# Loading the key down- and up-projection weights in two halves, with the first fold group on the tensor engine waiting half by half

A Trainium2 kernel in raw Bass, reviewed for correctness before it was run.

## The reference

~~~python
import numpy as np
import jax
import jax.numpy as jnp
def _softmax(x, axis=-1):
    return jax.nn.softmax(x, axis=axis)
def _gelu(x):
    return jax.nn.gelu(x, approximate=True)
def _silu(x):
    return jax.nn.silu(x)
def _sigmoid(x):
    return jax.nn.sigmoid(x)
def _layernorm(x, axis=-1, eps=1e-05):
    m = jnp.mean(x, axis=axis, keepdims=True)
    v = jnp.var(x, axis=axis, keepdims=True)
    return (x - m) / jnp.sqrt(v + eps)
def _scatter_add(tgt, idx, src, axis=0):
    return tgt.at[idx].add(src)
def _segment_sum(src, seg, n):
    return jax.ops.segment_sum(src, seg, n)
kernel_name = 'mk_adaln_attn_ffn_d1_seqx_r8_3db5d1'
def setup_inputs(seed: int=0):
    np.random.seed(seed)
    _w = jnp.asarray
    def _rec_inputs():
        import jax
        import jax.numpy as jnp
        _rk = jax.random.key(seed)
        x = -7.109e-05 + 0.9999 * jax.random.normal(jax.random.fold_in(_rk, 1), (128, 32, 512), jnp.float32)
        _lenS = 32 - jax.random.randint(jax.random.fold_in(_rk, 7), (128,), 0, max(1, 32 // 4) + 1, jnp.int32)
        _lenS2 = 32 - jax.random.randint(jax.random.fold_in(_rk, 8), (128,), 0, max(1, 32 // 4) + 1, jnp.int32)
        itok_B_0_15 = jax.random.randint(jax.random.fold_in(_rk, 11), (128,), 0, 16, jnp.int32)
        itok_B_78_3631 = jax.random.randint(jax.random.fold_in(_rk, 12), (128,), 78, 454, jnp.int32)
        return (x, itok_B_0_15, itok_B_78_3631)
    x, itok_B_0_15, itok_B_78_3631 = _rec_inputs()
    def _L0_cond_setup():
        import jax, jax.numpy as jnp
        import numpy as np
        B, C, T = (64, 32, 512)
        S, D = (16, 32)
        key = jax.random.key(seed)
        k1, k2, k3 = jax.random.split(key, 3)
        x = jax.random.normal(k1, (B, C, T), dtype=jnp.float32)
        condition = jax.random.randint(k2, (B,), 0, S, dtype=jnp.int64)
        bound = float(np.sqrt(6.0 / C))
        weights = jax.random.uniform(k3, (S, C, D), dtype=jnp.float32, minval=-bound, maxval=bound)
        return {'x': x, 'condition': condition, 'weights': weights}
    _L0_cond_all = _L0_cond_setup()
    _L0_cond_in = {k: v for k, v in _L0_cond_all.items() if k in ('weights',)}
    del _L0_cond_all
    def _L0_attn_setup():
        import jax, jax.numpy as jnp
        import numpy as np
        HIDDEN = 512
        N_HEADS = 32
        KV_HEADS = 8
        HEAD_DIM = 128
        LOW_RANK = 64
        TOP_K_ROPE = 32
        ROPE_THETA = 10000.0
        B, S = (2, 256)
        GROUPS = N_HEADS // KV_HEADS
        _half = HEAD_DIM // 2
        _m = np.ones(_half, dtype=bool)
        _m[:TOP_K_ROPE] = False
        _m = np.concatenate([_m, _m])
        NOPE_MASK = np.tile(_m, KV_HEADS)
        ROPE_IDX = jnp.asarray(np.where(~NOPE_MASK)[0])
        NOPE_IDX = jnp.asarray(np.where(NOPE_MASK)[0])
        R_DIM = int((~NOPE_MASK).sum())
        C_DIM = LOW_RANK * KV_HEADS
        def _rope_tables(seq_len, dtype):
            inv_freq = 1.0 / ROPE_THETA ** (np.arange(0, HEAD_DIM, 2, dtype=np.float32) / HEAD_DIM)
            pos = np.arange(seq_len, dtype=np.float32)
            freqs = np.outer(pos, inv_freq)
            emb = np.concatenate([freqs, freqs], axis=-1)
            return (jnp.asarray(np.cos(emb), dtype), jnp.asarray(np.sin(emb), dtype))
        def _rotate_half(x):
            x1, x2 = (x[..., :HEAD_DIM // 2], x[..., HEAD_DIM // 2:])
            return jnp.concatenate([-x2, x1], axis=-1)
        key = jax.random.key(seed)
        ks = jax.random.split(key, 7)
        s = 0.02
        return {'hidden_states': jax.random.normal(ks[0], (B, S, HIDDEN), jnp.float32), 'Wq': jax.random.normal(ks[1], (N_HEADS * HEAD_DIM, HIDDEN), jnp.float32) * s, 'Wkr': jax.random.normal(ks[2], (R_DIM, HIDDEN), jnp.float32) * s, 'Wdk': jax.random.normal(ks[3], (C_DIM, HIDDEN), jnp.float32) * s, 'Wupk': jax.random.normal(ks[4], (KV_HEADS * HEAD_DIM - R_DIM, C_DIM), jnp.float32) * s, 'Wupv': jax.random.normal(ks[5], (KV_HEADS * HEAD_DIM, C_DIM), jnp.float32) * s, 'Wo': jax.random.normal(ks[6], (HIDDEN, N_HEADS * HEAD_DIM), jnp.float32) * s}
    _L0_attn_all = _L0_attn_setup()
    _L0_attn_in = {k: v for k, v in _L0_attn_all.items() if k in ('Wq', 'Wkr', 'Wdk', 'Wupk', 'Wupv', 'Wo')}
    del _L0_attn_all
    def _L0_cond2_setup():
        import math
        import jax, jax.numpy as jnp
        import numpy as np
        B, H, N, L = (16, 32, 64, 512)
        DT_MIN, DT_MAX = (0.001, 0.1)
        def _get_kernel(log_dt, C, log_A_real, A_imag, length):
            dt = jnp.exp(log_dt)
            Cc = C[..., 0] + 1j * C[..., 1]
            A = -jnp.exp(log_A_real) + 1j * A_imag
            dtA = A * dt[:, None]
            Ct = Cc * (jnp.exp(dtA) - 1.0) / A
            P = dtA[:, :, None] * jnp.arange(length, dtype=jnp.float32)
            K = 2.0 * jnp.einsum('hn,hnl->hl', Ct, jnp.exp(P)).real
            return K
        key = jax.random.key(seed)
        ks = jax.random.split(key, 5)
        u = jax.random.normal(ks[0], (B, H, L), dtype=jnp.float32)
        log_dt = jax.random.uniform(ks[1], (H,), dtype=jnp.float32) * (math.log(DT_MAX) - math.log(DT_MIN)) + math.log(DT_MIN)
        C = jax.random.normal(ks[2], (H, N, 2), dtype=jnp.float32)
        log_A_real = jnp.log(0.5 * jnp.ones((H, N), dtype=jnp.float32))
        A_imag = math.pi * jnp.broadcast_to(jnp.arange(N, dtype=jnp.float32), (H, N))
        D = jax.random.normal(ks[3], (H,), dtype=jnp.float32)
        length = jax.random.randint(ks[4], (B,), 1, L + 1, dtype=jnp.int32)
        return {'u': u, 'log_dt': log_dt, 'C': C, 'log_A_real': log_A_real, 'A_imag': A_imag, 'D': D, 'length': length}
    _L0_cond2_all = _L0_cond2_setup()
    _L0_cond2_in = {k: v for k, v in _L0_cond2_all.items() if k in ('log_dt', 'C', 'log_A_real', 'A_imag', 'D')}
    del _L0_cond2_all
    def _L0_ffn_setup():
        import jax, jax.numpy as jnp
        import numpy as np
        NUM_EXPERTS = 8
        RANK = 32
        ALPHA = 16.0
        TOP_K = 2
        TEMPERATURE = 1.0
        GAMMA = 0.5
        SOFT_TOPK_TEMP = 0.5
        N_GRAM = 2
        EPS = 1e-06
        key = jax.random.key(seed)
        ks = jax.random.split(key, 6)
        d_in, d_out = (512, 512)
        Bsz, T = (4, 256)
        x = jax.random.normal(ks[0], (Bsz, T, d_in), dtype=jnp.float32)
        W = jax.random.normal(ks[1], (d_out, d_in), dtype=jnp.float32) / np.sqrt(d_in)
        b = jax.random.normal(ks[2], (d_out,), dtype=jnp.float32) * 0.01
        A = jax.random.normal(ks[3], (d_in, RANK), dtype=jnp.float32) / np.sqrt(d_in)
        Bmat = jax.random.normal(ks[4], (RANK, d_out), dtype=jnp.float32) * 0.01
        LiMEs = jax.random.normal(ks[5], (NUM_EXPERTS, RANK), dtype=jnp.float32) * 0.1
        return {'x': x, 'W': W, 'b': b, 'A': A, 'Bmat': Bmat, 'LiMEs': LiMEs}
    _L0_ffn_all = _L0_ffn_setup()
    _L0_ffn_in = {k: v for k, v in _L0_ffn_all.items() if k in ('W', 'b', 'A', 'Bmat', 'LiMEs')}
    del _L0_ffn_all
    return {'x': x, 'itok_B_0_15': itok_B_0_15, 'itok_B_78_3631': itok_B_78_3631, 'L0_cond_weights': _L0_cond_in['weights'], 'L0_attn_Wq': _L0_attn_in['Wq'], 'L0_attn_Wkr': _L0_attn_in['Wkr'], 'L0_attn_Wdk': _L0_attn_in['Wdk'], 'L0_attn_Wupk': _L0_attn_in['Wupk'], 'L0_attn_Wupv': _L0_attn_in['Wupv'], 'L0_attn_Wo': _L0_attn_in['Wo'], 'L0_cond2_log_dt': _L0_cond2_in['log_dt'], 'L0_cond2_C': _L0_cond2_in['C'], 'L0_cond2_log_A_real': _L0_cond2_in['log_A_real'], 'L0_cond2_A_imag': _L0_cond2_in['A_imag'], 'L0_cond2_D': _L0_cond2_in['D'], 'L0_ffn_W': _L0_ffn_in['W'], 'L0_ffn_b': _L0_ffn_in['b'], 'L0_ffn_A': _L0_ffn_in['A'], 'L0_ffn_Bmat': _L0_ffn_in['Bmat'], 'L0_ffn_LiMEs': _L0_ffn_in['LiMEs']}
def reference(x, itok_B_0_15, itok_B_78_3631, L0_cond_weights, L0_attn_Wq, L0_attn_Wkr, L0_attn_Wdk, L0_attn_Wupk, L0_attn_Wupv, L0_attn_Wo, L0_cond2_log_dt, L0_cond2_C, L0_cond2_log_A_real, L0_cond2_A_imag, L0_cond2_D, L0_ffn_W, L0_ffn_b, L0_ffn_A, L0_ffn_Bmat, L0_ffn_LiMEs):
    import jax
    import jax.numpy as jnp
    def _L0_cond_ref(x, condition, weights):
        import jax, jax.numpy as jnp
        import numpy as np
        B, C, T = (64, 32, 512)
        S, D = (16, 32)
        W = weights[condition]
        return jnp.einsum('bct,bcd->bdt', x, W)
    def _L0_attn_ref(hidden_states, Wq, Wkr, Wdk, Wupk, Wupv, Wo):
        import jax, jax.numpy as jnp
        import numpy as np
        HIDDEN = 512
        N_HEADS = 32
        KV_HEADS = 8
        HEAD_DIM = 128
        LOW_RANK = 64
        TOP_K_ROPE = 32
        ROPE_THETA = 10000.0
        B, S = (2, 256)
        GROUPS = N_HEADS // KV_HEADS
        _half = HEAD_DIM // 2
        _m = np.ones(_half, dtype=bool)
        _m[:TOP_K_ROPE] = False
        _m = np.concatenate([_m, _m])
        NOPE_MASK = np.tile(_m, KV_HEADS)
        ROPE_IDX = jnp.asarray(np.where(~NOPE_MASK)[0])
        NOPE_IDX = jnp.asarray(np.where(NOPE_MASK)[0])
        R_DIM = int((~NOPE_MASK).sum())
        C_DIM = LOW_RANK * KV_HEADS
        def _rope_tables(seq_len, dtype):
            inv_freq = 1.0 / ROPE_THETA ** (np.arange(0, HEAD_DIM, 2, dtype=np.float32) / HEAD_DIM)
            pos = np.arange(seq_len, dtype=np.float32)
            freqs = np.outer(pos, inv_freq)
            emb = np.concatenate([freqs, freqs], axis=-1)
            return (jnp.asarray(np.cos(emb), dtype), jnp.asarray(np.sin(emb), dtype))
        def _rotate_half(x):
            x1, x2 = (x[..., :HEAD_DIM // 2], x[..., HEAD_DIM // 2:])
            return jnp.concatenate([-x2, x1], axis=-1)
        bsz, q_len, _ = hidden_states.shape
        dt = hidden_states.dtype
        q = (hidden_states @ Wq.T).reshape(bsz, q_len, N_HEADS, HEAD_DIM).transpose(0, 2, 1, 3)
        k_r0 = hidden_states @ Wkr.T
        key_flat = jnp.zeros((bsz, q_len, KV_HEADS * HEAD_DIM), dt).at[..., ROPE_IDX].set(k_r0)
        k = key_flat.reshape(bsz, q_len, KV_HEADS, HEAD_DIM).transpose(0, 2, 1, 3)
        cos, sin = _rope_tables(q_len, dt)
        cos, sin = (cos[None, None], sin[None, None])
        q = q * cos + _rotate_half(q) * sin
        k = k * cos + _rotate_half(k) * sin
        k_r = k.transpose(0, 2, 1, 3).reshape(bsz, q_len, KV_HEADS * HEAD_DIM)[..., ROPE_IDX]
        c_kv = hidden_states @ Wdk.T
        k_c = c_kv @ Wupk.T
        v = (c_kv @ Wupv.T).reshape(bsz, q_len, KV_HEADS, HEAD_DIM).transpose(0, 2, 1, 3)
        key_full = jnp.zeros((bsz, q_len, KV_HEADS * HEAD_DIM), dt).at[..., NOPE_IDX].set(k_c).at[..., ROPE_IDX].set(k_r)
        k = key_full.reshape(bsz, q_len, KV_HEADS, HEAD_DIM).transpose(0, 2, 1, 3)
        k = jnp.repeat(k, GROUPS, axis=1)
        v = jnp.repeat(v, GROUPS, axis=1)
        scale = 1.0 / jnp.sqrt(jnp.asarray(HEAD_DIM, dt))
        scores = jnp.einsum('bhqd,bhkd->bhqk', q, k) * scale
        causal = jnp.tril(jnp.ones((q_len, q_len), bool))
        scores = jnp.where(causal[None, None], scores, jnp.asarray(-1000000000.0, dt))
        attn = jax.nn.softmax(scores, axis=-1)
        out = jnp.einsum('bhqk,bhkd->bhqd', attn, v)
        out = out.transpose(0, 2, 1, 3).reshape(bsz, q_len, N_HEADS * HEAD_DIM)
        return out @ Wo.T
    def _L0_cond2_ref(u, log_dt, C, log_A_real, A_imag, D, length):
        import math
        import jax, jax.numpy as jnp
        import numpy as np
        B, H, N, L = (16, 32, 64, 512)
        DT_MIN, DT_MAX = (0.001, 0.1)
        def _get_kernel(log_dt, C, log_A_real, A_imag, length):
            dt = jnp.exp(log_dt)
            Cc = C[..., 0] + 1j * C[..., 1]
            A = -jnp.exp(log_A_real) + 1j * A_imag
            dtA = A * dt[:, None]
            Ct = Cc * (jnp.exp(dtA) - 1.0) / A
            P = dtA[:, :, None] * jnp.arange(length, dtype=jnp.float32)
            K = 2.0 * jnp.einsum('hn,hnl->hl', Ct, jnp.exp(P)).real
            return K
        Bq, Hq, Lq = u.shape
        K = _get_kernel(log_dt, C, log_A_real, A_imag, Lq)
        n = 2 * Lq
        kf = jnp.fft.rfft(K, n=n)
        uf = jnp.fft.rfft(u, n=n)
        y = jnp.fft.irfft(uf * kf[None], n=n)[..., :Lq]
        y = y + u * D[:, None]
        mask = (jnp.arange(Lq)[None, :] < length[:, None]).astype(u.dtype)
        return y * mask[:, None, :]
    def _L0_ffn_ref(x, W, b, A, Bmat, LiMEs):
        import jax, jax.numpy as jnp
        import numpy as np
        NUM_EXPERTS = 8
        RANK = 32
        ALPHA = 16.0
        TOP_K = 2
        TEMPERATURE = 1.0
        GAMMA = 0.5
        SOFT_TOPK_TEMP = 0.5
        N_GRAM = 2
        EPS = 1e-06
        Bsz, T, d_in = x.shape
        E = LiMEs.shape[0]
        scaling = ALPHA / RANK
        H = jnp.einsum('btd,od->bto', x, W) + b
        z = jnp.einsum('btd,dr->btr', x, A)
        anchors = jnp.arange(N_GRAM - 1, T, N_GRAM)
        H_slice = H[:, anchors, :E]
        delta_slice = jnp.einsum('bar,er->bae', z[:, anchors], LiMEs)
        H_scale = jnp.maximum(jnp.max(jnp.abs(H_slice)), EPS)
        d_scale = jnp.maximum(jnp.max(jnp.abs(delta_slice)), EPS)
        logits = ((1.0 - GAMMA) * (H_slice / H_scale) + GAMMA * (delta_slice / d_scale)) / TEMPERATURE
        probs = jax.nn.softmax(logits, axis=-1)
        topk_vals, _ = jax.lax.top_k(probs, TOP_K)
        thresh = topk_vals[..., -1:]
        mask = jax.nn.sigmoid((probs - thresh) / SOFT_TOPK_TEMP)
        weights = probs * mask
        weights = weights / (jnp.sum(weights, axis=-1, keepdims=True) + 1e-09)
        weights_full = jnp.repeat(weights, N_GRAM, axis=1)
        p_mix = jnp.einsum('bte,er->btr', weights_full, LiMEs)
        delta = jnp.einsum('btr,ro->bto', z * p_mix, Bmat) * scaling
        return H + delta
    x = x + _L0_attn_ref(_L0_cond_ref(x, itok_B_0_15, L0_cond_weights), L0_attn_Wq, L0_attn_Wkr, L0_attn_Wdk, L0_attn_Wupk, L0_attn_Wupv, L0_attn_Wo)
    x = x + _L0_ffn_ref(_L0_cond2_ref(x, L0_cond2_log_dt, L0_cond2_C, L0_cond2_log_A_real, L0_cond2_A_imag, L0_cond2_D, itok_B_78_3631), L0_ffn_W, L0_ffn_b, L0_ffn_A, L0_ffn_Bmat, L0_ffn_LiMEs)
    return x
_drawn_inputs = setup_inputs
def setup_inputs(seed=0):
    import zlib
    import numpy as np
    out = dict(_drawn_inputs(seed))
    spreads = {'L0_cond2_log_A_real': (-0.6931471824645996, 0.2)}
    factors = {'L0_attn_Wupk': 3.451,
     'L0_ffn_b': 8.0,
     'L0_ffn_A': 8.0,
     'L0_ffn_Bmat': 8.0,
     'L0_ffn_LiMEs': 8.0}
    for name, (base, spread) in spreads.items():
        noise = np.random.default_rng([zlib.crc32(name.encode()), seed]).standard_normal(out[name].shape)
        drawn = base * np.exp(spread * noise) if base else spread * noise
        out[name] = jnp.asarray(drawn.astype(out[name].dtype))
    for name, factor in factors.items():
        out[name] = (out[name] * factor).astype(out[name].dtype)
    return out
~~~

## The kernel before

This version passed the check below.

Parts that the change does not touch are left out, as marked.

~~~python
from contextlib import ExitStack
import math
import numpy as np
import concourse.bass as bass
from concourse import mybir
F32 = mybir.dt.float32
F32R = mybir.dt.float32r
I32 = mybir.dt.int32
ALU = mybir.AluOpType
ACT = mybir.ActivationFunctionType
AX = mybir.AxisListType
P = 128
BATCH, SEQ, DM = 128, 32, 512
TOK = BATCH * SEQ
KB = DM // P
KVH, GRP, HD = 8, 4, 128
CH = 512
BCH = CH // SEQ
QTOK = 1024
NQ = TOK // QTOK
UPQ = KVH * (QTOK // CH)
TPC = CH // P
NST, NSTATE = 16, 64
NE, RANK = 8, 32
NC_, NF_ = 16, 32
NSEC = 5
SECW = [NC_, NC_, NF_, 1, 1]
SECO = [0, NC_, 2 * NC_, 2 * NC_ + NF_, 2 * NC_ + NF_ + 1]
NANG = 2 * NC_ + NF_ + 2
KPAD = P - 1 + DM + 1
SCALE = 1.0 / math.sqrt(HD)
TWO_PI = 2.0 * math.pi
PI_HEAD = 6.28125
PI_MID = float(np.float32(np.round((TWO_PI - PI_HEAD) * 2 ** 22) / 2 ** 22))
PI_TAIL = TWO_PI - PI_HEAD - PI_MID
LN2_HEAD = float(np.float32(np.round(math.log(2.0) * 2 ** 12) / 2 ** 12))
LN2_TAIL = math.log(2.0) - LN2_HEAD
MAGIC = float(1.5 * 2 ** 23)
C_ROPE = 0
C_MASK = C_ROPE + 4 * SEQ
C_ID = C_MASK + SEQ
C_PIDX = C_ID + P
C_LAG = C_PIDX + KB
C_PHASE = C_LAG + NANG
C_W = C_PHASE + 2 * NSEC
def constants():
    c = np.zeros((P, C_W), np.float32)
    inv = 1.0 / 10000.0 ** (np.arange(0, HD, 2, dtype=np.float32) / HD)
    freqs = np.outer(np.arange(SEQ, dtype=np.float32), inv)
    emb = np.concatenate([freqs, freqs], -1)
    cos, sin = np.cos(emb).T, np.sin(emb).T
    sin = np.concatenate([-sin[:64], sin[64:]], 0)
    roped = (np.arange(HD) % 64 < 32)[:, None]
    c[:, 0:SEQ], c[:, SEQ:2 * SEQ] = cos, sin
    c[:, 2 * SEQ:3 * SEQ], c[:, 3 * SEQ:4 * SEQ] = np.where(roped, cos, 1.0), np.where(roped, sin, 0.0)
    pos = np.arange(P) % SEQ
    c[:, C_MASK:C_MASK + SEQ] = np.where(np.arange(SEQ)[None] <= pos[:, None], 0.0, -1e9)
    c[:, C_ID:C_ID + P] = np.eye(P)
    c[:, C_PIDX:C_PIDX + KB] = np.arange(P)[:, None] + P * np.arange(KB)[None]
    coarse, fine = NF_ * np.arange(NC_), np.arange(NF_)
    c[:, C_LAG:C_LAG + NANG] = np.concatenate([coarse, coarse, fine, [0.5, 0.5]])[None]
    im = np.arange(P)[:, None] >= NSTATE
    quarter = np.where(im, 1, 0)
    turns = np.concatenate([quarter + 1, quarter, 1 - quarter, 0 * quarter, 0 * quarter + 1], 1) * 0.25
    c[:, C_PHASE:C_PHASE + NSEC] = turns
    c[:, C_PHASE + NSEC:C_PHASE + 2 * NSEC] = turns * TWO_PI
    return c
NCH = TOK // CH
HQ = GRP * CH
class Shared:
    pass
def shared(nc, ctx):
    def sb(name, shape, dt=F32):
        return ctx.enter_context(nc.sbuf_tensor(name, shape, dt))
    def sem(name):
        return ctx.enter_context(nc.semaphore(name))
    sh = Shared()
    sh.cst = sb("cst", [P, C_W])
    sh.x2 = sb("x2", [P, NCH, KB, CH])
    sh.bdc = sb("bdc", [P, QTOK // P, P])
    sh.lens_i = sb("lens_i", [P, BATCH], I32)
    flat = sh.x2[:].rearrange("p c o t -> p (c o t)")
    sh.xt = flat[:, 0:2 * HQ].rearrange("p (t f) -> p t f", f=DM)
    sh.stage = flat[:, 2 * HQ:3 * HQ].rearrange("p (b j n) -> p b j n", b=2, j=2)
    sh.qT = flat[:, 3 * HQ:4 * HQ].rearrange("p (g t) -> p g t", g=GRP)
    sh.swapped = flat[:, 4 * HQ:4 * HQ + 5 * CH].rearrange("p (i t) -> p i t", i=5)
    sh.kT, sh.vT, sh.sc = (flat[:, 4 * HQ + i * CH:4 * HQ + (i + 1) * CH] for i in (5, 6, 7))
    sh.zrow = flat[0:SEQ, 4 * HQ + 5 * CH:4 * HQ + 5 * CH + P]
    sh.kern = flat[0:NC_, 4 * HQ + 6 * CH:4 * HQ + 8 * CH].rearrange("p (h c) -> p h c", c=NF_)
    sh.acc = sh.x2[:, NCH - 2:, :, :]
    sh.cst_in, sh.len_in = sem("cst_in"), sem("len_in")
    sh.x_in, sh.bdc_in = sem("x_in"), sem("bdc_in")
    sh.stage_in = [sem("stage_in0"), sem("stage_in1")]
    sh.w_lo_done = sem("w_lo_done")
    sh.acc_done = sem("acc_done")
    sh.kpad_out = sem("kpad_out")
    sh.x2_in = sem("x2_in")
    sh.toep_in = [sem(f"toep_in{i}") for i in range(4)]
    return sh
def load_tokens(sp, io, sh, q):
    for i in range(2):
        sp.dma_start(sh.xt[:, 4 * i:4 * i + 4, :],
                     io["x_tok"][bass.ds(q * QTOK + i * 512, 512), :].rearrange("(t p) f -> p t f", p=P))\
          .then_inc(sh.x_in, 16)
def load_cond(sp, scratch, sh, q):
    for b in range(4):
        sp.dma_start(sh.bdc[32 * b:32 * b + 32, :, 32 * b:32 * b + 32],
                     scratch["wg"].rearrange("(t b) (c d) -> b c t d", b=4, c=SEQ)
                     [b, :, bass.ds(q * (QTOK // P), QTOK // P), :]).then_inc(sh.bdc_in, 16)
def load_queries(sp, io, sh, kind, place, head):
    src = io["wqT"].rearrange("(k p) (m n) -> p k m n", p=P, n=GRP * HD)[
        :, 2 * kind:2 * kind + 2, bass.ds(head, 1), :]
    sp.dma_start(sh.stage[:, place % 2, :, :].unsqueeze(2), src).then_inc(sh.stage_in[place % 2], 16)
def load_toeplitz(sp, scratch, sh, dst, s, i):
    base = scratch["kpad"][bass.ds(s, 1), 0:DM]
    src = bass.AP(tensor=base.tensor, offset=base.offset, ap=[[1, P], [1, DM]])
    sp.dma_start(dst, src).then_inc(sh.toep_in[i], 16)
def weights_and_ssm(nc, io, scratch, sh):
    with ExitStack() as ctx:
        def sb(name, shape, dt=F32):
            return ctx.enter_context(nc.sbuf_tensor(name, shape, dt))
        def sem(name):
            return ctx.enter_context(nc.semaphore(name))
        cst = sh.cst
        wdk = sb("a_wdk", [P, KB, DM])
        wupk = sb("a_wupk", [P, KB, DM])
        wupv = sb("a_wupv", [P, KB, KVH * HD])
        wkr = sb("a_wkr", [P, KB, DM])
        wkv = sb("a_wkv", [P, 2, KVH, 2 * HD])
        condi = sb("a_condi", [NST, BATCH], I32)
        condf = sb("a_condf", [NST, BATCH])
        onehot = sb("a_onehot", [NST, BATCH])
        wcond = sb("a_wcond", [NST, SEQ * SEQ])
        wg = sb("a_wg", [P, SEQ * SEQ])
        par = sb("a_par", [P, 5, SEQ])
        dskip = sb("a_dskip", [1, SEQ])
        eab = sb("a_eab", [P, 2, SEQ])
        ek = sb("a_ek", [P, 2, SEQ])
        er_ = sb("a_er", [P, 2, SEQ])
        ei_ = sb("a_ei", [P, 2, SEQ], I32)
        xy = sb("a_xy", [P, 2, SEQ])
        tnh = sb("a_tnh", [P, SEQ])
        mag = sb("a_mag", [P, SEQ, NC_ + NF_])
        ang = sb("a_ang", [P, SEQ, NANG])
        turn = sb("a_turn", [P, SEQ, NANG])
        sn = sb("a_sn", [P, SEQ, NANG])
        tmp = sb("a_tmp", [P, 16, SEQ])
        lft = sb("a_lft", [P, SEQ, NC_])
        lf2 = sb("a_lf2", [P, SEQ, NC_])
        rgt = sb("a_rgt", [P, SEQ, NF_])
        kern, zrow = sh.kern, sh.zrow
        pe = [ctx.enter_context(nc.psum_tensor(f"a_pe{i}", [P, 512], F32)) for i in range(6)]
        pg = ctx.enter_context(nc.psum_tensor("a_pg", [P, 2, 512], F32))
        cst_in, ssm_in, cond_in = sh.cst_in, sem("a_ssm_in"), sem("a_cond_in")
        wdk_in, wupk_in, wupv_in, wkr_in = (sem(f"a_{x}_in") for x in ("wdk", "wupk", "wupv", "wkr"))
        hot = sem("a_hot")
        gathered = sem("a_gathered")
        wg_ready = sem("a_wg_ready")
        folded = sem("a_folded")
        unfolded = sem("a_unfolded")
        roped = sem("a_roped")
        xy_ready, mag_ready = sem("a_xy_ready"), sem("a_mag_ready")
        mags, ang_ready, sines = sem("a_mags"), sem("a_ang_ready"), sem("a_sines")
        factors = sem("a_factors")
        kernel_mm = sem("a_kernel_mm")
        kern_ready = sem("a_kern_ready")
        zeroed = sem("a_zeroed")
        chain = sem("a_chain")
        wg_out = sem("a_wg_out")
        wkv_out = [sem("a_wkv_out0"), sem("a_wkv_out1")]
        block = ctx.enter_context(nc.Block())
        @block.sync
        def _(sp):
            sp.dma_start(cst[:], io["consts"]).then_inc(cst_in, 16)
            sp.dma_start(condi[:], io["cond"].partition_broadcast(NST)).then_inc(cond_in, 16)
            for n, name in ((0, "log_A_real"), (2, "A_imag"), (3, "C_re"), (4, "C_im")):
                for half in range(2):
                    sp.dma_start(par[half * NSTATE:(half + 1) * NSTATE, n, :], io[name]).then_inc(ssm_in, 16)
            sp.dma_start(par[:, 1, :], io["log_dt"].partition_broadcast(P)).then_inc(ssm_in, 16)
            sp.dma_start(dskip[:], io["D"].rearrange("(a h) -> a h", a=1)).then_inc(ssm_in, 16)
            sp.dma_start(wcond[:], io["w_cond"]).then_inc(cond_in, 16)
            sp.dma_start(wdk[:], io["wdk"].rearrange("(c p) n -> p c n", p=P)).then_inc(wdk_in, 16)
            sp.dma_start(wupk[:], io["wupkT"].rearrange("(c p) n -> p c n", p=P)).then_inc(wupk_in, 16)
            sp.dma_start(wupv[:], io["wupvT"].rearrange("(c p) n -> p c n", p=P)).then_inc(wupv_in, 16)
            sp.dma_start(wkr[:], io["wkrT"].rearrange("(c p) n -> p c n", p=P)).then_inc(wkr_in, 16)
            sp.wait_ge(wg_ready, 2)
            sp.dma_start(scratch["wg"], wg[:]).then_inc(wg_out, 16)
            load_tokens(sp, io, sh, 0)
            for kind in range(2):
                sp.wait_ge(sh.w_lo_done, 2 * kind + 1)
                load_queries(sp, io, sh, kind, kind, 0)
            sp.wait_ge(wg_out, 16)
            load_cond(sp, scratch, sh, 0)
            sp.dma_start(sh.lens_i[:], io["length"].partition_broadcast(P)).then_inc(sh.len_in, 16)
            for m in range(KB):
                sp.wait_ge(unfolded, 3 * (m + 1))
                sp.wait_ge(roped, m + 1)
                sp.dma_start(scratch["wkv"][m], wkv[:, m % 2, :, :]).then_inc(wkv_out[m % 2], 16)
            sp.wait_ge(zeroed, 1)
            sp.dma_start(scratch["kpad"][:, 0:P - 1], zrow[:, 0:P - 1]).then_inc(sh.kpad_out, 16)
            sp.wait_ge(kern_ready, 3)
            sp.dma_start(scratch["kpad"][:, P - 1:P - 1 + DM].rearrange("h (a c) -> a h c", c=NF_),
                         kern).then_inc(sh.kpad_out, 16)
            sp.wait_ge(wkv_out[0], 32)
            sp.wait_ge(wkv_out[1], 32)
        @block.gpsimd
        def _(pool):
            pool.memset(sh.stage[:, 0, 0, 0:1], 0.0).then_inc(sh.w_lo_done, 1)
            pool.memset(sh.bdc[:], 0.0).then_inc(sh.w_lo_done, 1)
            pool.memset(sh.stage[:, 1, 0, 0:1], 0.0).then_inc(sh.w_lo_done, 1)
            pool.memset(zrow, 0.0).then_inc(zeroed, 1)
        @block.scalar
        def _(act):
            for j in range(2):
                act.wait_ge(gathered, j + 1)
                act.activation(wg[:, j * 512:(j + 1) * 512], pg[:, j, :], ACT.Copy).then_inc(wg_ready, 1)
            act.wait_ge(xy_ready, 1)
            act.activation(tnh[:], xy[:, 0, :], ACT.Tanh, scale=0.5).then_inc(mags, 1)
            act.wait_ge(mag_ready, 1)
            act.activation(mag[:], mag[:], ACT.Exp).then_inc(mags, 1)
            for m in range(KB):
                if m == 2:
                    act.wait_ge(ang_ready, 1)
                    act.activation(sn[:], ang[:], ACT.Sin).then_inc(sines, 1)
                if m >= 2:
                    act.wait_ge(wkv_out[m % 2], 16)
                act.wait_ge(folded, 3 * m + 1)
                act.activation(wkv[:, m % 2, :, 0:HD].rearrange("p h (a r) -> p h a r", a=2)[:, :, :, 32:64],
                               pe[m % 2 * 3][:].rearrange("p (h a r) -> p h a r", h=KVH, a=2), ACT.Copy).then_inc(unfolded, 1)
                for j in range(2):
                    act.wait_ge(folded, 3 * m + 2 + j)
                    act.activation(wkv[:, m % 2, 4 * j:4 * j + 4, HD:2 * HD],
                                   pe[m % 2 * 3 + 1 + j][:].rearrange("p (h d) -> p h d", h=4), ACT.Copy).then_inc(unfolded, 1)
        @block.tensor
        def _(t):
            t.wait_ge(hot, 1)
            for j in range(2):
                t.matmul(pg[:, j, :], onehot[:], wcond[:, j * 512:(j + 1) * 512],
                         start=True, stop=True).then_inc(gathered, 1)
            t.wait_ge(wdk_in, 16)
            t.wait_ge(wupk_in, 16)
            for m in range(KB):
                for j in range(3):
                    if m == 0 and j == 1:
                        t.wait_ge(wupv_in, 16)
                    if m >= 2:
                        t.wait_ge(unfolded, 3 * (m - 2) + j + 1)
                    for c in range(KB):
                        w = wupk[:, c, :] if j == 0 else wupv[:, c, (j - 1) * 512:j * 512]
                        mm = t.matmul(pe[m % 2 * 3 + j][:], wdk[:, c, m * P:(m + 1) * P], w, start=c == 0, stop=c == KB - 1)
                    mm.then_inc(folded, 1)
            t.wait_ge(factors, 2)
            t.wait_ge(wg_ready, 2)
            for h in range(SEQ):
                mm = t.matmul(pg[0:NC_, h // 16, (h % 16) * NF_:(h % 16 + 1) * NF_], lft[:, h, :], rgt[:, h, :],
                              start=True, stop=True)
            mm.then_inc(kernel_mm, 1)
        @block.vector
        def _(v):
            done = [0]
            def then(ins):
                done[0] += 1
                ins.then_inc(chain, 1)
                v.wait_ge(chain, done[0])
            def mul(out, a, b):
                then(v.tensor_tensor(out, a, b, ALU.mult))
            def add(out, a, b, op=ALU.add):
                then(v.tensor_tensor(out, a, b, op))
            v.wait_ge(cond_in, 32)
            v.wait_ge(cst_in, 16)
            then(v.tensor_copy(condf[:], condi[:]))
            v.tensor_scalar(onehot[:], condf[:], cst[0:NST, C_PIDX:C_PIDX + 1], None, ALU.is_equal).then_inc(hot, 1)
            ea, dt = eab[:, 0, :], eab[:, 1, :]
            x, y = xy[:, 0, :], xy[:, 1, :]
            v.wait_ge(ssm_in, 160)
            logs = par[:, 0:2, :]
            then(v.tensor_scalar(ek[:], logs, 1.0 / math.log(2.0), MAGIC, ALU.mult, ALU.add))
            then(v.tensor_scalar(ek[:], ek[:], -MAGIC, -126.0, ALU.add, ALU.max))
            then(v.tensor_scalar(ek[:], ek[:], 127.0, None, ALU.min))
            then(v.scalar_tensor_tensor(er_[:], ek[:], -LN2_HEAD, logs, ALU.mult, ALU.add))
            then(v.scalar_tensor_tensor(er_[:], ek[:], -LN2_TAIL, er_[:], ALU.mult, ALU.add))
            then(v.tensor_scalar(ek[:], ek[:], 127.0, None, ALU.add))
            then(v.tensor_copy(ei_[:], ek[:]))
            then(v.tensor_scalar(ei_[:], ei_[:], 23, None, ALU.logical_shift_left))
            then(v.tensor_scalar(eab[:], er_[:], 1.0 / math.factorial(8), None, ALU.mult))
            for order in range(7, 0, -1):
                then(v.scalar_tensor_tensor(eab[:], eab[:], 1.0 / math.factorial(order), er_[:], ALU.add, ALU.mult))
            then(v.scalar_tensor_tensor(eab[:], eab[:], 1.0, ei_[:].bitcast(F32), ALU.add, ALU.mult))
            mul(x, ea, dt)
            then(v.tensor_scalar(x, x, -1.0, None, ALU.mult))
            v.tensor_tensor(y, par[:, 2, :], dt, ALU.mult).then_inc(xy_ready, 1)
            v.wait_ge(xy_ready, 1)
            v.tensor_tensor(mag[:], x.unsqueeze(2).to_broadcast([P, SEQ, NC_ + NF_]),
                            cst[:, C_LAG + NC_:C_LAG + NC_ + NC_ + NF_].unsqueeze(1).to_broadcast([P, SEQ, NC_ + NF_]),
                            ALU.mult).then_inc(mag_ready, 1)
            mul(ang[:], y.unsqueeze(2).to_broadcast([P, SEQ, NANG]),
                cst[:, C_LAG:C_LAG + NANG].unsqueeze(1).to_broadcast([P, SEQ, NANG]))
            for s in range(NSEC):
                a, b = SECO[s], SECO[s] + SECW[s]
                then(v.tensor_scalar(turn[:, :, a:b], ang[:, :, a:b], 1.0 / TWO_PI,
                                     cst[:, C_PHASE + s:C_PHASE + s + 1], ALU.mult, ALU.add))
            then(v.tensor_scalar(turn[:], turn[:], MAGIC, None, ALU.add))
            then(v.tensor_scalar(turn[:], turn[:], -MAGIC, None, ALU.add))
            for part in (PI_HEAD, PI_MID, PI_TAIL):
                then(v.scalar_tensor_tensor(ang[:], turn[:], -part, ang[:], ALU.mult, ALU.add))
            for s in range(NSEC):
                a, b = SECO[s], SECO[s] + SECW[s]
                then(v.tensor_scalar(ang[:, :, a:b], ang[:, :, a:b],
                                     cst[:, C_PHASE + NSEC + s:C_PHASE + NSEC + s + 1], None, ALU.add))
            then(v.tensor_scalar(turn[:], ang[:], 1.0 / TWO_PI, MAGIC, ALU.mult, ALU.add))
            then(v.tensor_scalar(turn[:], turn[:], -MAGIC, None, ALU.add))
            then(v.scalar_tensor_tensor(ang[:], turn[:], -TWO_PI, ang[:], ALU.mult, ALU.add))
            then(v.tensor_scalar(ang[:], ang[:], 3.1415925, None, ALU.min))
            v.tensor_scalar(ang[:], ang[:], -3.1415925, None, ALU.max).then_inc(ang_ready, 1)
            v.wait_ge(wkr_in, 16)
            for m in range(KB):
                if m >= 2:
                    v.wait_ge(wkv_out[m % 2], 16)
                v.tensor_copy(wkv[:, m % 2, :, 0:HD].rearrange("p h (a r) -> p h a r", a=2)[:, :, :, 0:32],
                              wkr[:, m, :].rearrange("p (h a r) -> p h a r", h=KVH, a=2)).then_inc(roped, 1)
            em, e0, s2, er, ei, ar2, inv, mr, mi, cr, ci, t0, t1 = [tmp[:, i, :] for i in range(13)]
            v.wait_ge(mags, 2)
            then(v.tensor_scalar(e0, tnh[:], -1.0, 1.0, ALU.mult, ALU.add))
            then(v.reciprocal(em, e0))
            then(v.scalar_tensor_tensor(em, em, 2.0, tnh[:], ALU.mult, ALU.mult))
            v.wait_ge(sines, 1)
            sh, chf = sn[:, :, SECO[3]], sn[:, :, SECO[4]]
            mul(s2, sh, sh)
            then(v.tensor_scalar(s2, s2, 2.0, None, ALU.mult))
            then(v.tensor_scalar(t0, s2, -1.0, 1.0, ALU.mult, ALU.add))
            mul(er, em, t0)
            add(er, er, s2, ALU.subtract)
            mul(t1, sh, chf)
            then(v.tensor_scalar(e0, em, 1.0, 2.0, ALU.add, ALU.mult))
            mul(ei, e0, t1)
            ai = par[:, 2, :]
            mul(ar2, ea, ea)
            mul(t0, ai, ai)
            add(ar2, ar2, t0)
            then(v.reciprocal(inv, ar2))
            mul(t0, er, ea)
            mul(t1, ei, ai)
            add(mr, t1, t0, ALU.subtract)
            mul(mr, mr, inv)
            mul(t0, ei, ea)
            mul(t1, er, ai)
            add(mi, t0, t1)
            then(v.scalar_tensor_tensor(mi, mi, -1.0, inv, ALU.mult, ALU.mult))
            mul(t0, par[:, 3, :], mr)
            mul(t1, par[:, 4, :], mi)
            add(cr, t0, t1, ALU.subtract)
            then(v.tensor_scalar(cr, cr, 2.0, None, ALU.mult))
            mul(t0, par[:, 3, :], mi)
            mul(t1, par[:, 4, :], mr)
            add(ci, t0, t1)
            then(v.tensor_scalar(ci, ci, 2.0, None, ALU.mult))
            mul(lft[:], sn[:, :, 0:NC_], cr.unsqueeze(2).to_broadcast([P, SEQ, NC_]))
            mul(lf2[:], sn[:, :, NC_:2 * NC_], ci.unsqueeze(2).to_broadcast([P, SEQ, NC_]))
            add(lft[:], lft[:], lf2[:], ALU.subtract)
            v.tensor_tensor(lft[:], lft[:], mag[:, :, 0:NC_], ALU.mult).then_inc(factors, 1)
            v.tensor_tensor(rgt[:], sn[:, :, 2 * NC_:2 * NC_ + NF_], mag[:, :, NC_:NC_ + NF_],
                            ALU.mult).then_inc(factors, 1)
            v.wait_ge(kernel_mm, 1)
            for j in range(2):
                v.tensor_copy(kern[:, 16 * j:16 * j + 16, :], pg[0:NC_, j, :].rearrange("p (h c) -> p h c", h=16))\
                 .then_inc(kern_ready, 1)
            v.wait_ge(kern_ready, 2)
            v.tensor_tensor(kern[0:1, :, 0], kern[0:1, :, 0], dskip[:], ALU.add).then_inc(kern_ready, 1)
def attention(nc, io, scratch, sh):
    with ExitStack() as ctx:
        def sb(name, shape, dt=F32):
            return ctx.enter_context(nc.sbuf_tensor(name, shape, dt))
        def sem(name):
            return ctx.enter_context(nc.semaphore(name))
        cst, bdc, xt, stage, qT, swapped, kT, vT, acc = (
            sh.cst, sh.bdc, sh.xt, sh.stage, sh.qT, sh.swapped, sh.kT, sh.vT, sh.acc)
        sc = sh.sc.rearrange("p (a k) -> p a k", k=SEQ)
        h_hi, h_lo = sb("h_hi", [P, KB, QTOK], F32R), sb("h_lo", [P, KB, QTOK], F32R)
        wq_hi, wq_lo = (sb(f"wq_{x}", [P, 2, KB, GRP * HD], F32R) for x in ("hi", "lo"))
        wkv_hi, wkv_lo = (sb(f"wkv_{x}", [P, 2, KB, 2 * HD], F32R) for x in ("hi", "lo"))
        wo_hi, wo_lo = (sb(f"wo_{x}", [P, GRP, DM], F32R) for x in ("hi", "lo"))
        v_hi, v_lo = (sb(f"v_{x}", [P, TPC, HD], F32R) for x in ("hi", "lo"))
        pr = sb("b_pr", [P, GRP * TPC, SEQ])
        red = sb("b_red", [P, 2, GRP * TPC])
        rcp = sb("b_rcp", [P, GRP * TPC])
        diag_hi, diag_lo = (sb(f"diag_{x}", [P, TPC, 4, GRP * SEQ], F32R) for x in ("hi", "lo"))
        o_hi, o_lo = sb("o_hi", [P, GRP, CH], F32R), sb("o_lo", [P, GRP, CH], F32R)
        proj = [ctx.enter_context(nc.psum_tensor(f"proj{i}", [P, 512], F32)) for i in range(3)]
        ps = ctx.enter_context(nc.psum_tensor("scores", [P, 512], F32))
        ob = [ctx.enter_context(nc.psum_tensor(f"outs{i}", [P, 512], F32)) for i in range(4)]
        first_banks = proj + ob + [ps]
        cst_in, x_in, bdc_in, stage_in, w_lo_done, acc_done = (
            sh.cst_in, sh.x_in, sh.bdc_in, sh.stage_in, sh.w_lo_done, sh.acc_done)
        acc_in = [sem("acc_in0"), sem("acc_in1")]
        acc_out = [sem("acc_out0"), sem("acc_out1")]
        w_hi_done = sem("w_hi_done")
        cleared = sem("b_cleared")
        h_mm, h_hi_done, h_lo_done = sem("h_mm"), sem("h_hi_done"), sem("h_lo_done")
        proj_done = sem("proj_done")
        swap_done = sem("swap_done")
        cos_done = sem("cos_done")
        sin_done = sem("sin_done")
        rope_done = sem("rope_done")
        vT_done = sem("vT_done")
        v_mm = sem("v_mm")
        v_hi_done, v_lo_done = sem("v_hi_done"), sem("v_lo_done")
        scores_done = sem("scores_done")
        turned = sem("turned")
        smax = sem("smax")
        exp_done = sem("exp_done")
        keys_done = sem("keys_done")
        diag_hi_done, diag_lo_done = sem("diag_hi_done"), sem("diag_lo_done")
        pv_done, o_hi_done, o_lo_done = sem("pv_done"), sem("o_hi_done"), sem("o_lo_done")
        wo_done = sem("wo_done")
        block = ctx.enter_context(nc.Block())
        Q0, Q1, Q2, KEYS, VALUES, Q3 = range(6)
        ROPED = (Q0, Q1, Q2, KEYS, Q3)
        ropes = {"q": (cst[:, C_ROPE:C_ROPE + SEQ], cst[:, C_ROPE + SEQ:C_ROPE + 2 * SEQ]),
                 "k": (cst[:, C_ROPE + 2 * SEQ:C_ROPE + 3 * SEQ], cst[:, C_ROPE + 3 * SEQ:C_ROPE + 4 * SEQ])}
        def head(i):
            return 3 if i == Q3 else i
        def target(i):
            return kT[:] if i == KEYS else qT[:, head(i), :]
        def by_position(ap):
            return ap.rearrange("p (b s) -> p b s", s=SEQ)
        def table(i, which):
            return ropes["k" if i == KEYS else "q"][which].unsqueeze(1).to_broadcast([P, BCH, SEQ])
        QA, QB, OA, OB, KV = range(5)
        FIRST_PIECES = ((0, QA, 0), (1, QB, 0), (2, KV, 0))
        def pieces(w, kinds, last=False):
            if last:
                return [(5 * w + 3 + kind - OA, kind, w) for kind in kinds if kind in (OA, OB)]
            return [(5 * w + 3 + kind, kind, 1 - w) for kind in kinds]
        def half(kind, part, w, j):
            if kind == KV:
                return (wkv_hi, wkv_lo)[part][:, w, 2 * j:2 * j + 2, :].rearrange("p k n -> p (k n)")
            if kind in (OA, OB):
                return (wo_hi, wo_lo)[part][:, 2 * (kind - OA) + j, :]
            return (wq_hi, wq_lo)[part][:, w, 2 * kind + j, :]
        def prev(n):
            return not isinstance(n, int) or n > 0
        def early(u, last):
            return pieces(u // 2 % 2, (OA, OB), last) if u % 2 else []
        def late(u, last):
            return pieces(u // 2 % 2, (KV,) if u % 2 else (QA, QB), last)
        def schedule(eng, mix, step, finish):
            def middle(q, last):
                with eng.Fori(0, 3) as j:
                    for u in range(1, 5):
                        step(u, q * UPQ + j * 4 + u, q * 4 + j + u // 4, q, False)
                for u in range(13, 16):
                    step(u, q * UPQ + u, q * 4 + 3, q, last and u >= 14)
            mix(0)
            step(0, 0, 0, 0, False)
# ... lines 455 to 459 left out
        def mixes(u, last):
            return u == UPQ - 1 and not last
        MIX_TILES = ((0, 1, 2), (3, 4, 5), (6, 7), ())
        @block.sync
        def _(sp):
# ... lines 465 to 473 left out
            def load_piece(pair, place, kind, own, following):
                sp.wait_ge(w_lo_done, pair * 20 + (2 * place + 1))
                sp.wait_ge(cst_in, 16)
                if kind in (QA, QB):
                    load_queries(sp, io, sh, kind, place, following)
                    return
                dst = stage[:, place % 2, :, :]
                if kind == KV:
                    src = scratch["wkv"].rearrange("k p h n -> p k h n")[:, :, bass.ds(following, 1), :]
                    dst = dst.rearrange("p a (k n) -> p (a k) n", k=2).unsqueeze(2)
                else:
                    g = 2 * (kind - OA)
                    src = io["woT"].rearrange("(h g p) o -> p h g o", p=P, g=GRP)[:, bass.ds(own, 1), g:g + 2, :]
                    dst = dst.unsqueeze(1)
                sp.dma_start(dst, src).then_inc(stage_in[place % 2], 16)
            def load_pair(pair, in_quarter, after, last, q=None):
                for w in range(2):
                    own = in_quarter * 2 + w
                    following = after if w else in_quarter * 2 + 1
                    if q is not None and w == 0:
                        store_sums(q, 0)
                    final = last and w == 1
                    for place, kind, _ in pieces(w, (QA, QB), final):
                        load_piece(pair, place, kind, own, following)
                    if q is not None and w == 0:
                        next_sums(q, 0)
                        store_sums(q, 1)
# ... lines 501 to 638 left out
        def _(v):
# ... lines 640 to 691 left out
            def accumulate(n, c, tiles=((),) * KB, q=None, unit=True):
                for o in range(KB):
# ... lines 694 to 696 left out
                    for t in tiles[o]:
                        h_lo_tile(t, q)
                    if o == KB - 2 and unit:
                        v_low(n)
            def step(u, n, pair, q, last):
# ... lines 702 to 733 left out
        def _(t_):
# ... lines 735 to 741 left out
            def item(i, u, n):
                w, c = (u // 2) % 2, u % 2
                if i >= KEYS:
                    t_.wait_ge(cos_done, n * 5 + (i - KEYS + 1))
                elif prev(n) and i == Q0:
                    t_.wait_ge(cos_done, n * 5 - 1)
                elif prev(n) and i == Q1:
                    t_.wait_ge(vT_done, n)
                elif prev(n):
# ... lines 751 to 795 left out
            def step(u, n, pair, q, last):
                if u % 2 == 0:
                    t_.wait_ge(w_lo_done, n * 5 + (9 if prev(n) else 7))
                for i in (Q0, Q1, Q2, KEYS, VALUES):
                    if i == KEYS and not prev(n):
                        t_.wait_ge(w_lo_done, 9)
                    item(i, u, n)
# ... lines 803 to 836 left out
def ssm_and_ffn(nc, io, scratch, sh, out):
    ANCH = TOK // 2
    NT = ANCH // P
    EARLY = 2
    SPLIT = 3
    HU = 4
    with ExitStack() as ctx:
        def sb(name, shape, dt=F32):
            return ctx.enter_context(nc.sbuf_tensor(name, shape, dt))
        def sem(name):
            return ctx.enter_context(nc.semaphore(name))
# ... lines 848 to 872 left out
        bank = [ctx.enter_context(nc.psum_tensor(f"c_ps{i}", [P, 512], F32)) for i in range(8)]
# ... lines 874 to 936 left out
        def _(t_):
# ... lines 938 to 969 left out
            def base(c, whole):
                for o in range(KB):
                    t_.wait_ge(base_done, c * KB + (o + 1))
                    for k in range(KB):
                        mm = t_.matmul(bank[o][:], wT[:, k, o * P:(o + 1) * P], yT[:, k, bass.ds(c * CH, CH)],
                                       start=k == 0, stop=k == KB - 1 and not whole)
                    if whole:
                        mm = t_.matmul(bank[o][:], b_split[:, o * P:(o + 1) * P], z_split[:, bass.ds(c * CH, CH)],
# ... lines 978 to 1027 left out
        def _(v):
            done = [0]
            def then(ins):
                done[0] += 1
                ins.then_inc(chain, 1)
                v.wait_ge(chain, done[0])
            def per_token(ap):
                return ap.unsqueeze(2).to_broadcast([P, NT, NE])
# ... lines 1036 to 1127 left out
def program(nc, io, out):
    scratch = {
        "wg": nc.dram_tensor("wg_scratch", [BATCH, SEQ * SEQ], F32, kind="Internal").ap(),
        "wkv": nc.dram_tensor("wkv_scratch", [KB, P, KVH, 2 * HD], F32, kind="Internal").ap(),
        "kpad": nc.dram_tensor("kpad_scratch", [SEQ, KPAD], F32, kind="Internal").ap(),
        "x2T": nc.dram_tensor("x2T_scratch", [NCH - 2, P, KB, CH], F32, kind="Internal").ap(),
# ... lines 1134 to 1139 left out
def layouts(x, itok_B_0_15, itok_B_78_3631, L0_cond_weights, L0_attn_Wq, L0_attn_Wkr, L0_attn_Wdk, L0_attn_Wupk,
# ... lines 1141 to 1147 left out
    return {
        "consts": constants(),
        "x_tok": tok, "xT": rev(tok.T, 0), "cond": itok_B_0_15, "length": itok_B_78_3631,
        "w_cond": L0_cond_weights.reshape(NST, SEQ * SEQ),
        "wqT": L0_attn_Wq.T, "wkrT": L0_attn_Wkr.T, "wdk": L0_attn_Wdk, "wupkT": L0_attn_Wupk.T,
        "wupvT": L0_attn_Wupv.T, "woT": rev(L0_attn_Wo.T, 1),
        "log_dt": L0_cond2_log_dt, "C_re": L0_cond2_C[..., 0].T, "C_im": L0_cond2_C[..., 1].T,
# ... lines 1155 to 1159 left out
def kernel(**inputs):
# ... lines 1161 to 1164 left out
    for name, a in layouts(**{k: np.asarray(v) for k, v in inputs.items()}).items():
        a = np.ascontiguousarray(a)
        arrays[f"in_{name}"] = a
        io[name] = nc.dram_tensor(f"in_{name}", a.shape, mybir.dt.from_np(a.dtype), kind="ExternalInput").ap()
    out = nc.dram_tensor("out", [DM, TOK], F32, kind="ExternalOutput").ap()
# ... lines 1170 to 1174 left out
~~~

## The change

The phase that folds `wdk` with `wupk` used to wait for both full weight loads before its first matmul. Each load is now cut into two halves of two contraction chunks, issued alternately, so the first halves of both matrices arrive early. The tensor engine starts chunks 0 and 1 of the first group once the first halves are in, and waits for the second halves only at chunk 2. Compute should then begin sooner and overlap the rest of the transfer.

~~~diff
--- before.py
+++ after.py
@@ -178,10 +178,12 @@
                     sp.dma_start(par[half * NSTATE:(half + 1) * NSTATE, n, :], io[name]).then_inc(ssm_in, 16)
             sp.dma_start(par[:, 1, :], io["log_dt"].partition_broadcast(P)).then_inc(ssm_in, 16)
             sp.dma_start(dskip[:], io["D"].rearrange("(a h) -> a h", a=1)).then_inc(ssm_in, 16)
             sp.dma_start(wcond[:], io["w_cond"]).then_inc(cond_in, 16)
-            sp.dma_start(wdk[:], io["wdk"].rearrange("(c p) n -> p c n", p=P)).then_inc(wdk_in, 16)
-            sp.dma_start(wupk[:], io["wupkT"].rearrange("(c p) n -> p c n", p=P)).then_inc(wupk_in, 16)
+            for i in (0, 2):
+                for dst, name, done in ((wdk, "wdk", wdk_in), (wupk, "wupkT", wupk_in)):
+                    sp.dma_start(dst[:, i:i + 2, :], io[name].rearrange("(c p) n -> p c n", p=P)[:, i:i + 2, :])\
+                      .then_inc(done, 16)
             sp.dma_start(wupv[:], io["wupvT"].rearrange("(c p) n -> p c n", p=P)).then_inc(wupv_in, 16)
             sp.dma_start(wkr[:], io["wkrT"].rearrange("(c p) n -> p c n", p=P)).then_inc(wkr_in, 16)
             sp.wait_ge(wg_ready, 2)
             sp.dma_start(scratch["wg"], wg[:]).then_inc(wg_out, 16)
@@ -236,17 +238,18 @@
             t.wait_ge(hot, 1)
             for j in range(2):
                 t.matmul(pg[:, j, :], onehot[:], wcond[:, j * 512:(j + 1) * 512],
                          start=True, stop=True).then_inc(gathered, 1)
-            t.wait_ge(wdk_in, 16)
-            t.wait_ge(wupk_in, 16)
             for m in range(KB):
                 for j in range(3):
                     if m == 0 and j == 1:
                         t.wait_ge(wupv_in, 16)
                     if m >= 2:
                         t.wait_ge(unfolded, 3 * (m - 2) + j + 1)
                     for c in range(KB):
+                        if m == 0 and j == 0 and c % 2 == 0:
+                            t.wait_ge(wdk_in, 8 * c + 16)
+                            t.wait_ge(wupk_in, 8 * c + 16)
                         w = wupk[:, c, :] if j == 0 else wupv[:, c, (j - 1) * 512:j * 512]
                         mm = t.matmul(pe[m % 2 * 3 + j][:], wdk[:, c, m * P:(m + 1) * P], w, start=c == 0, stop=c == KB - 1)
                     mm.then_inc(folded, 1)
             t.wait_ge(factors, 2)
~~~

## The check

The check is the build for the chip, then a run in the instruction-level simulator with its race detector on. The run must end, and the outputs must be finite and agree with the reference within bounds. The ways it can end:

A. it passes
B. a data race: two accesses to the same memory (SBUF, PSUM or DRAM) that nothing orders, a PSUM bank conflict among them
C. a semaphore race: a wait that different increments can meet, or an increment or clear that is not ordered with a wait and can change what the wait sees
D. deadlock or hang: instructions wait on each other for ever, whether the build finds the cycle, the simulator stops, or the run times out
E. NaN or inf turns up in an output or on the way
F. wrong values: finite, but they differ from the reference by more than the check allows
G. a read of memory that was never written or still holds another tile's data, or an access out of bounds
H. the build refuses the kernel: no space, an operand or instruction that the hardware rules do not allow, or a check of the builder such as low-precision accumulation
I. the chip stops the program with an error

## The review, before the run

**Indices and shapes.** `dst[:, i:i + 2, :]` and the rearranged DRAM view sliced `[:, i:i + 2, :]` are both `[128, 2, 512]`. The values `i` = 0 and 2 cover all four chunks once. Chunk `c` still sits at `wdk[:, c, :]` and `wupk[:, c, :]`, so the contraction is unchanged. The names `wdk` and `wupkT` match the keys in `layouts`. Slicing after a rearrange is already done in `load_queries`.

**Counts.** Each of `wdk_in` and `wupk_in` receives two increments of 16, ending at 32. The waits are `8 * c + 16`, that is 16 at c = 0 and 32 at c = 2. Both are reachable, so there is no deadlock. No other visible code in this phase waits on these semaphores. The sync queue issues the four loads with no wait among them.

**Later groups.** Groups after m = 0, j = 0 have no wait on `wdk_in`. They run on the same engine after the wait for 32, which means all data of each matrix has landed. `wupv` keeps its own semaphore and its wait at j = 1.

**PSUM.** The banks `pe[...]` are used as before. A wait in the middle of an accumulation group is harmless: `start=c == 0` and `stop=c == KB - 1` are unchanged, and no other matmul enters that bank meanwhile. `folded` still increments once per group.

**Numerics.** The operands, dtype and summation order are the same.

**Which increments meet the wait for 16.** This is the doubtful place. Both halves of `wdk` are in flight together and both execute `.then_inc(done, 16)` on one semaphore. Nothing makes the second half wait for the first: the sync engine issues wdk[0:2], wupk[0:2], wdk[2:4], wupk[2:4] back to back.

The DMA page of the Trainium skill says a DMA's 16 is made of increments from up to 16 engines that finish independently. It also says completion is not FIFO per issuing engine, and asks for one semaphore per in-flight slot. With 128 partitions each half uses 16 engines. If ten engines have finished both halves, they contribute 20, so `t.wait_ge(wdk_in, 16)` passes while six engines still owe data of the first half. The matmul at c = 0 would then read `wdk[:, 0, :]` in partitions not yet written.

The same holds for `wupk_in`. Treating each DMA as one unit of 16 does not help: without an order between the two, the second half's 16 could meet the wait meant for the first. The wait for 32 at c = 2 is sound, since 32 needs both transfers whole. The old waits were sound because one DMA fed each semaphore.

**Comparison with the rest of the kernel.** Where a partial count matters, the visible code separates semaphores or serialises the DMAs. Examples are `stage_in0`/`stage_in1`, `wkv_out0`/`wkv_out1` and the four `toep_in`. For `ssm_in` (160) and `cond_in` (32) several DMAs share a semaphore, but the wait is for the full total. The new code is the visible place that waits for an intermediate total of concurrent DMAs.

**How it would show.** The race detector should refuse the intermediate wait as one that either transfer's increments can satisfy. It could also be reported as a data race between the DMA write of `wdk` and the matmul read. If the simulator counted same-queue DMAs as ordered, the run would pass with correct values. Actual bad values or NaN are unlikely to come first.

Least trust: `t.wait_ge(wdk_in, 8 * c + 16)` at c = 0, and its twin on `wupk_in`. Separate semaphores per half, each awaited at 16, would close it.

A 0.08, B 0.06, C 0.82, D 0.01, E 0.005, F 0.005, G 0.01, H 0.005, I 0.005

Forecast: C.

## The result

The version failed with a semaphore race.

~~~text
SemaphoreRace: PE (I-153) waits for semaphore $116 a_wdk_in >= 16, which can be met by SP (I-65) (incremented it to 16) and also by SP (I-67) (incremented it to 32): on hardware the wait may pass after either.
~~~

## The repair

A later version passed the same check. Against the failing version:

~~~diff
--- before.py
+++ after.py
@@ -146,19 +146,20 @@
         sn = sb("a_sn", [P, SEQ, NANG])
         tmp = sb("a_tmp", [P, 16, SEQ])
         lft = sb("a_lft", [P, SEQ, NC_])
         lf2 = sb("a_lf2", [P, SEQ, NC_])
         rgt = sb("a_rgt", [P, SEQ, NF_])
         kern, zrow = sh.kern, sh.zrow
         pe = [ctx.enter_context(nc.psum_tensor(f"a_pe{i}", [P, 512], F32)) for i in range(6)]
         pg = ctx.enter_context(nc.psum_tensor("a_pg", [P, 2, 512], F32))
         cst_in, ssm_in, cond_in = sh.cst_in, sem("a_ssm_in"), sem("a_cond_in")
-        wdk_in, wupk_in, wupv_in, wkr_in = (sem(f"a_{x}_in") for x in ("wdk", "wupk", "wupv", "wkr"))
+        wupv_in, wkr_in = sem("a_wupv_in"), sem("a_wkr_in")
+        keys_in = [sem("a_keys_in0"), sem("a_keys_in1")]
         hot = sem("a_hot")
         gathered = sem("a_gathered")
         wg_ready = sem("a_wg_ready")
         folded = sem("a_folded")
         unfolded = sem("a_unfolded")
         roped = sem("a_roped")
         xy_ready, mag_ready = sem("a_xy_ready"), sem("a_mag_ready")
         mags, ang_ready, sines = sem("a_mags"), sem("a_ang_ready"), sem("a_sines")
         factors = sem("a_factors")
@@ -174,21 +175,21 @@
             sp.dma_start(cst[:], io["consts"]).then_inc(cst_in, 16)
             sp.dma_start(condi[:], io["cond"].partition_broadcast(NST)).then_inc(cond_in, 16)
             for n, name in ((0, "log_A_real"), (2, "A_imag"), (3, "C_re"), (4, "C_im")):
                 for half in range(2):
                     sp.dma_start(par[half * NSTATE:(half + 1) * NSTATE, n, :], io[name]).then_inc(ssm_in, 16)
             sp.dma_start(par[:, 1, :], io["log_dt"].partition_broadcast(P)).then_inc(ssm_in, 16)
             sp.dma_start(dskip[:], io["D"].rearrange("(a h) -> a h", a=1)).then_inc(ssm_in, 16)
             sp.dma_start(wcond[:], io["w_cond"]).then_inc(cond_in, 16)
             for i in (0, 2):
-                for dst, name, done in ((wdk, "wdk", wdk_in), (wupk, "wupkT", wupk_in)):
+                for dst, name in ((wdk, "wdk"), (wupk, "wupkT")):
                     sp.dma_start(dst[:, i:i + 2, :], io[name].rearrange("(c p) n -> p c n", p=P)[:, i:i + 2, :])\
-                      .then_inc(done, 16)
+                      .then_inc(keys_in[i // 2], 16)
             sp.dma_start(wupv[:], io["wupvT"].rearrange("(c p) n -> p c n", p=P)).then_inc(wupv_in, 16)
             sp.dma_start(wkr[:], io["wkrT"].rearrange("(c p) n -> p c n", p=P)).then_inc(wkr_in, 16)
             sp.wait_ge(wg_ready, 2)
             sp.dma_start(scratch["wg"], wg[:]).then_inc(wg_out, 16)
             load_tokens(sp, io, sh, 0)
             for kind in range(2):
                 sp.wait_ge(sh.w_lo_done, 2 * kind + 1)
                 load_queries(sp, io, sh, kind, kind, 0)
             sp.wait_ge(wg_out, 16)
@@ -241,20 +242,19 @@
                          start=True, stop=True).then_inc(gathered, 1)
             for m in range(KB):
                 for j in range(3):
                     if m == 0 and j == 1:
                         t.wait_ge(wupv_in, 16)
                     if m >= 2:
                         t.wait_ge(unfolded, 3 * (m - 2) + j + 1)
                     for c in range(KB):
                         if m == 0 and j == 0 and c % 2 == 0:
-                            t.wait_ge(wdk_in, 8 * c + 16)
-                            t.wait_ge(wupk_in, 8 * c + 16)
+                            t.wait_ge(keys_in[c // 2], 32)
                         w = wupk[:, c, :] if j == 0 else wupv[:, c, (j - 1) * 512:j * 512]
                         mm = t.matmul(pe[m % 2 * 3 + j][:], wdk[:, c, m * P:(m + 1) * P], w, start=c == 0, stop=c == KB - 1)
                     mm.then_inc(folded, 1)
             t.wait_ge(factors, 2)
             t.wait_ge(wg_ready, 2)
             for h in range(SEQ):
                 mm = t.matmul(pg[0:NC_, h // 16, (h % 16) * NF_:(h % 16 + 1) * NF_], lft[:, h, :], rgt[:, h, :],
                               start=True, stop=True)
             mm.then_inc(kernel_mm, 1)
~~~

## Why

Two loads feed one semaphore, and the tensor engine waits for half of their sum. In the sync block the loop `for i in (0, 2):` issues `wdk` half 0, `wupk` half 0, `wdk` half 1, `wupk` half 1, each with `.then_inc(done, 16)`. No `wait_ge` stands between them, so all four may be in flight together. Both `wdk` halves increment `wdk_in`.

On the tensor engine the wait is `t.wait_ge(wdk_in, 8 * c + 16)`. It asks for 16 at c = 0 and 32 at c = 2. Only the c = 0 wait asks for 16, so the tool's "a_wdk_in >= 16" is that one. Only two DMAs increment `wdk_in`, so SP (I-65) is the first half and SP (I-67) the second.

The wait for 16 is meant to say that chunks 0 and 1 have landed. It only says that 16 increments have arrived. As the DMA page of the Trainium skill has it, a DMA's 16 is made of single increments from engines that finish independently. Ten engines that have finished both halves give 20 while six still owe the first half. The tool describes the same fault with whole DMAs: the wait "can be met by" either one, and "on hardware the wait may pass after either".

The wait for 32 at c = 2 is not ambiguous, because 32 is the sum of everything that increments the semaphore. The version before was sound for the same reason: one DMA of 16 and a wait for 16.

An intermediate count on a shared semaphore is not wrong in itself. `act.wait_ge(wkv_out[m % 2], 16)` at m = 2 is safe. The next DMA on `wkv_out[0]` is issued only after `sp.wait_ge(unfolded, 3 * (m + 1))`, that is 9. The scalar engine reaches 9 only after passing its own wait. The new loads have no such link.

The repair regroups the semaphores by half instead of by matrix. `.then_inc(keys_in[i // 2], 16)` sends `wdk` half 0 and `wupk` half 0 to `keys_in[0]`, and the two second halves to `keys_in[1]`. Each receives 2 × 16 = 32, and `t.wait_ge(keys_in[c // 2], 32)` waits for all of it at c = 0 and at c = 2.

Two DMAs still share a semaphore, but only their full total can satisfy the wait. That cures the fault: no increment from a second half can count towards the first. The early start on chunks 0 and 1 is kept.

All the repair's lines serve this cure: the new declarations, the dropped `done` in the loop tuple, the new increment and the new wait. `wupv_in` and `wkr_in` are only declared in another form.

The message names `a_wdk_in` alone. `wupk_in` has the same increments and waits, so the same complaint would be expected there, but no run shows it. The runs do not show whether the failing version's output values would have been wrong. They also give no timing gain from the split.

## On a chip

By the Trainium skill's page on DMA it could do harm: two DMAs in flight on one semaphore can let an intermediate wait pass early, and stale reads from this were observed on trn2 in a test program. Here the first matmuls could take `wdk` or `wupk` partitions that have not landed, giving silently wrong folded weights. No chip run of this kernel is shown.

## The review in hindsight

The review was right, in letter and in cause. The deciding step was to set the intermediate wait of 16 against a total of 32 and ask which increments could make up the 16: "Nothing makes the second half wait for the first". It then closed the wait for 32 as sound, and contrasted the new code with the separate semaphores or serialised DMAs elsewhere.

It held open that the simulator might count DMAs of the same queue as ordered. The run settles that for these two DMAs: both were issued by SP, and the checker still lists both as able to meet the wait.

Its proposed fix, separate semaphores per half each awaited at 16, has not been run. The repair that passed uses fewer semaphores by joining both matrices of one half and waiting for the full 32.

## What to carry to other kernels

When one DMA is split into pieces so that compute can start early, list every increment that can reach each semaphore before its wait. For a wait below the total, check that the later DMAs cannot be issued until the DMAs it counts have landed in full; issue order on one queue does not provide this. Group semaphores by what is awaited together, so that each wait asks for the full sum of its semaphore, as `keys_in[c // 2]` at 32 does.
